# Layer-0 edge-row gathers: sharing the single-tile row loads between the SP and ACT queues

A Trainium2 kernel in Tile, reviewed for correctness before it was run.

## The reference

~~~python
import numpy as np
import jax
import jax.numpy as jnp
def _softmax(x, axis=-1):
    return jax.nn.softmax(x, axis=axis)
def _gelu(x):
    return jax.nn.gelu(x, approximate=True)
def _silu(x):
    return jax.nn.silu(x)
def _sigmoid(x):
    return jax.nn.sigmoid(x)
def _layernorm(x, axis=-1, eps=1e-05):
    m = jnp.mean(x, axis=axis, keepdims=True)
    v = jnp.var(x, axis=axis, keepdims=True)
    return (x - m) / jnp.sqrt(v + eps)
def _scatter_add(tgt, idx, src, axis=0):
    return tgt.at[idx].add(src)
def _segment_sum(src, seg, n):
    return jax.ops.segment_sum(src, seg, n)
kernel_name = 'mk_gnn_resnorm_d1_gnn_r8_859a8e'
def setup_inputs(seed: int=0):
    np.random.seed(seed)
    _w = jnp.asarray
    def _rec_inputs():
        import jax
        import jax.numpy as jnp
        _gk = jax.random.key(seed)
        x = -0.0003713 + 1 * jax.random.normal(jax.random.fold_in(_gk, 1), (12500, 128), jnp.float32)
        src = jax.random.randint(jax.random.fold_in(_gk, 2), (200000,), 0, 12500, jnp.int32)
        dst = jax.random.randint(jax.random.fold_in(_gk, 3), (200000,), 0, 12500, jnp.int32)
        _o = jnp.argsort(dst, stable=True)
        src = src[_o]
        dst = dst[_o]
        edge_type_8 = jax.random.randint(jax.random.fold_in(_gk, 12), (200000,), 0, 8, jnp.int32)
        return (x, src, dst, edge_type_8)
    x, src, dst, edge_type_8 = _rec_inputs()
    def _L0_gnn_setup():
        import jax, jax.numpy as jnp
        import numpy as np
        N_NODES = 12500
        N_EDGES = 200000
        HIDDEN = 128
        N_REL = 8
        N_BASES = 8
        N_LAYERS = 2
        def _rgcn_conv(x, src, dst, et, basis, comp, root, bias):
            W = jnp.einsum('rb,bio->rio', comp, basis)
            xw = jnp.einsum('ni,rio->nro', x, W)
            msgs = xw[src, et]
            seg = dst * N_REL + et
            summed = jax.ops.segment_sum(msgs, seg, num_segments=N_NODES * N_REL)
            cnt = jax.ops.segment_sum(jnp.ones((msgs.shape[0],), x.dtype), seg, num_segments=N_NODES * N_REL)
            mean = summed / jnp.maximum(cnt, 1.0)[:, None]
            agg = mean.reshape(N_NODES, N_REL, HIDDEN).sum(axis=1)
            return agg + x @ root + bias
        key = jax.random.key(seed)
        ks = jax.random.split(key, 8)
        x = jax.random.normal(ks[0], (N_NODES, HIDDEN), dtype=jnp.float32)
        edge_index = jax.random.randint(ks[1], (2, N_EDGES), 0, N_NODES, dtype=jnp.int64)
        edge_type = jax.random.randint(ks[2], (N_EDGES,), 0, N_REL, dtype=jnp.int64)
        s = 1.0 / np.sqrt(HIDDEN)
        basis = jax.random.normal(ks[3], (N_LAYERS, N_BASES, HIDDEN, HIDDEN), dtype=jnp.float32) * s
        comp = jax.random.normal(ks[4], (N_LAYERS, N_REL, N_BASES), dtype=jnp.float32) * (1.0 / np.sqrt(N_BASES))
        root = jax.random.normal(ks[5], (N_LAYERS, HIDDEN, HIDDEN), dtype=jnp.float32) * s
        bias = jnp.zeros((N_LAYERS, HIDDEN), dtype=jnp.float32)
        return {'x': x, 'edge_index': edge_index, 'edge_type': edge_type, 'basis': basis, 'comp': comp, 'root': root, 'bias': bias}
    _L0_gnn_all = _L0_gnn_setup()
    _L0_gnn_in = {k: v for k, v in _L0_gnn_all.items() if k in ('basis', 'comp', 'root', 'bias')}
    del _L0_gnn_all
    return {'x': x, 'src': src, 'dst': dst, 'edge_type_8': edge_type_8, 'L0_gnn_basis': _L0_gnn_in['basis'], 'L0_gnn_comp': _L0_gnn_in['comp'], 'L0_gnn_root': _L0_gnn_in['root'], 'L0_gnn_bias': _L0_gnn_in['bias']}
def reference(x, src, dst, edge_type_8, L0_gnn_basis, L0_gnn_comp, L0_gnn_root, L0_gnn_bias):
    import jax
    import jax.numpy as jnp
    def _L0_gnn_ref(x, edge_index, edge_type, basis, comp, root, bias):
        import jax, jax.numpy as jnp
        import numpy as np
        N_NODES = 12500
        N_EDGES = 200000
        HIDDEN = 128
        N_REL = 8
        N_BASES = 8
        N_LAYERS = 2
        def _rgcn_conv(x, src, dst, et, basis, comp, root, bias):
            W = jnp.einsum('rb,bio->rio', comp, basis)
            xw = jnp.einsum('ni,rio->nro', x, W)
            msgs = xw[src, et]
            seg = dst * N_REL + et
            summed = jax.ops.segment_sum(msgs, seg, num_segments=N_NODES * N_REL)
            cnt = jax.ops.segment_sum(jnp.ones((msgs.shape[0],), x.dtype), seg, num_segments=N_NODES * N_REL)
            mean = summed / jnp.maximum(cnt, 1.0)[:, None]
            agg = mean.reshape(N_NODES, N_REL, HIDDEN).sum(axis=1)
            return agg + x @ root + bias
        src, dst = (edge_index[0], edge_index[1])
        h = x
        for l in range(N_LAYERS):
            h_new = _rgcn_conv(h, src, dst, edge_type, basis[l], comp[l], root[l], bias[l])
            h_new = jax.nn.relu(h_new)
            h = h_new + h
        return h
    edge_index = jnp.stack([src, dst])
    x = _layernorm(x + _L0_gnn_ref(x, edge_index, edge_type_8, L0_gnn_basis, L0_gnn_comp, L0_gnn_root, L0_gnn_bias), axis=-1)
    return x
_drawn_inputs = setup_inputs
def setup_inputs(seed=0):
    import zlib
    import numpy as np
    out = dict(_drawn_inputs(seed))
    spreads = {'L0_gnn_bias': (0.0, 0.1)}
    factors = {}
    for name, (base, spread) in spreads.items():
        noise = np.random.default_rng([zlib.crc32(name.encode()), seed]).standard_normal(out[name].shape)
        drawn = base * np.exp(spread * noise) if base else spread * noise
        out[name] = jnp.asarray(drawn.astype(out[name].dtype))
    for name, factor in factors.items():
        out[name] = (out[name] * factor).astype(out[name].dtype)
    return out
~~~

## The kernel before

This version passed the check below.

Parts that the change does not touch are left out, as marked.

~~~python
from contextlib import ExitStack
import concourse.bass as bass
import concourse.tile as tile
from concourse import mybir
from concourse.masks import make_identity
from concourse._compat import with_exitstack
F32 = mybir.dt.float32
F16 = mybir.dt.float16
I32 = mybir.dt.int32
U8 = mybir.dt.uint8
BF16 = mybir.dt.bfloat16
AF = mybir.ActivationFunctionType
ALU = mybir.AluOpType
AX = mybir.AxisListType
PSUM = bass.MemoryType.PSUM
DRAM = bass.MemoryType.DRAM
P_MAX = 128
@with_exitstack
def general_path(
    ctx: ExitStack,
    tc: tile.TileContext,
    x: bass.AP,
# ... lines 23 to 30 left out
):
    nc = tc.nc
    P = 128
    N, D = x.shape
    E = src.shape[0]
    L, NB = basis.shape[0], basis.shape[1]
    R = comp.shape[1]
    NT = (N + P - 1) // P
    G = 4
    NACC = 2
    T = -(-E // (P * G)) * G
    NG = T // G
    FULL = E // T
    TAIL = E - FULL * T
    ROWS = NT * P * R
    SPARE = N * R + R
    assert SPARE + P <= ROWS and D == P and FULL == P - 1 and R * NT <= 1024
    const = ctx.enter_context(tc.tile_pool(name="g_const", bufs=1))
    dram = ctx.enter_context(tc.tile_pool(name="g_dram", bufs=1, space=DRAM))
    src_i = const.tile([P, T], I32, name="src_i")
    key_f = const.tile([P, T], F32, name="key_f")
    lo_h = const.tile([P, T], F16, name="lo_h")
    hk_f = const.tile([P, T], F32, name="hk_f")
    pad0 = 96
    with tc.tile_pool(name="g_edges", bufs=1) as ep:
        dst_i = ep.tile([P, T], I32, name="dst_i")
        et_i = ep.tile([P, T], I32, name="et_i")
# ... lines 58 to 62 left out
        ia = ep.tile([P, T], I32, name="ia")
        fa = ep.tile([P, T], F32, name="fa")
        etf = ep.tile([P, T], F32, name="etf")
# ... lines 66 to 70 left out
        ib = ep.tile([P, T], I32, name="ib")
        fb = ep.tile([P, T], F32, name="fb")
# ... lines 73 to 75 left out
    ident = const.tile([P, P], F32, name="ident")
    make_identity(nc, ident)
    jmp = const.tile([P, P], I32, name="jmp")
    nc.gpsimd.iota(jmp, pattern=[[1, P]], base=0, channel_multiplier=-1)
    earlier = const.tile([P, P], F32, name="earlier")
    nc.vector.tensor_scalar(earlier, jmp, 0.0, None, op0=ALU.is_lt)
    lo_io = const.tile([P, P], F16, name="lo_io")
    nc.gpsimd.iota(lo_io, pattern=[[1, P]], base=0, channel_multiplier=0,
                   allow_small_or_imprecise_dtypes=True)
    hk_io = const.tile([P, NT * R], F16, name="hk_io")
    nc.gpsimd.iota(hk_io, pattern=[[1, NT * R]], base=0, channel_multiplier=0,
                   allow_small_or_imprecise_dtypes=True)
    spare = const.tile([P, 1], F32, name="spare")
    nc.gpsimd.iota(spare, pattern=[[0, 1]], base=SPARE, channel_multiplier=1,
                   allow_small_or_imprecise_dtypes=True)
    eps = const.tile([P, 1], F32, name="eps")
    nc.vector.memset(eps, 1e-5)
    FREE = ROWS * D // P
    ZC = FREE // 14
    accs = [[dram.tile([ROWS, D], F32, name=f"acc{l}_{i}") for i in range(NACC)] for l in range(L)]
    h1_d = dram.tile([N, D], F32, name="h1_d")
# ... lines 97 to 101 left out
    w_sb = const.tile([P, L, R + 1, D], F32, name="w_sb")
    bias_sb = const.tile([P, L, D], F32, name="bias_sb")
    x_sb = const.tile([P, NT, D], F32, name="x_sb")
    h1_sb = const.tile([P, NT, D], F32, name="h1_sb")
    inv = const.tile([P, NT * R], F32, name="inv")
    idx = const.tile([P, T], I32, name="idx")
    def weights():
        with tc.tile_pool(name="g_wload", bufs=1) as wp:
            comp_sb = wp.tile([P, L * R * NB], F32, name="comp_sb")
# ... lines 111 to 114 left out
            for l in range(L):
                b_sb = wp.tile([P, NB, D], F32, name="b_sb")
# ... lines 117 to 126 left out
        NF = N // P
# ... lines 128 to 132 left out
    def edges(l, table, cnt):
        AHEAD = 3
        with ExitStack() as es:
            gp = es.enter_context(tc.tile_pool(name=f"g_gp{l}", bufs=AHEAD + 2))
            wk = es.enter_context(tc.tile_pool(name=f"g_wk{l}", bufs=2))
            pk_p = es.enter_context(tc.tile_pool(name=f"g_pk{l}", bufs=3, space=PSUM))
            pa_p = es.enter_context(tc.tile_pool(name=f"g_pa{l}", bufs=3, space=PSUM))
            rows = {}
            def gather(g):
                rows[g] = gp.tile([P, G, D], F32, name="rows")
# ... lines 143 to 149 left out
            for g in range(NG):
                ts = slice(g * G, (g + 1) * G)
                pk = pk_p.tile([P, G, P], F32, name="pk")
# ... lines 153 to 155 left out
                same = wk.tile([P, G, P], F32, name="same", bufs=3)
                nc.vector.tensor_tensor(same, pk, key_f[:, ts].unsqueeze(2).to_broadcast([P, G, P]),
                                        op=ALU.is_equal)
                if l == 0:
                    dup = wk.tile([P, G, P], F32, name="dup")
                    nc.vector.tensor_tensor(dup, same, earlier[:, None, :].to_broadcast([P, G, P]),
                                            op=ALU.mult)
                    n_dup = wk.tile([P, G], F32, name="n_dup")
                    nc.vector.tensor_reduce(n_dup, dup, axis=AX.X, op=ALU.max)
                    off = wk.tile([P, G], F32, name="off")
# ... lines 166 to 168 left out
                    lo1 = wk.tile([P, G, P], F16, name="lo1")
# ... lines 170 to 172 left out
                    hk1 = wk.tile([P, G, NT * R], F16, name="hk1")
# ... lines 174 to 183 left out
                pa = pa_p.tile([P, G, D], F32, name="pa")
                for j in range(G):
                    nc.tensor.matmul(pa[:, j, :], same[:, j, :], xg[:, j, :], start=True, stop=True)
                sums = gp.tile([P, G, D], F32, name="sums")
# ... lines 188 to 196 left out
    def nodes(l, h_sb):
        last = l == L - 1
        with ExitStack() as es:
            sp = es.enter_context(tc.tile_pool(name=f"g_sp{l}", bufs=2))
            wk = es.enter_context(tc.tile_pool(name=f"g_nw{l}", bufs=2))
            pt_p = es.enter_context(tc.tile_pool(name=f"g_pt{l}", bufs=2, space=PSUM))
            po_p = es.enter_context(tc.tile_pool(name=f"g_po{l}", bufs=2, space=PSUM))
            for nt in range(NT):
# ... lines 205 to 207 left out
                for i in range(NACC):
                    si = sp.tile([P, R * D], F32, name=f"s{i}")
# ... lines 210 to 212 left out
                diag = wk.tile([P, R, P], F32, name="diag")
# ... lines 214 to 216 left out
                mT = wk.tile([P, R + 1, P], F32, name="mT")
                for r0 in range(0, R + 1, 4):
                    r1 = min(r0 + 4, R + 1)
                    pt = pt_p.tile([P, 4, P], F32, name=f"pt{r0}", bufs=2)
# ... lines 221 to 228 left out
                po = po_p.tile([P, D], F32, name="po")
                for r in range(R + 1):
                    nc.tensor.matmul(po[:n], mT[:, r, :n], w_sb[:, l, r, :], start=(r == 0), stop=(r == R))
                y = wk.tile([P, D], F32, name="y")
                nc.vector.tensor_add(y[:n], po[:n], bias_sb[:n, l, :])
                h_new = wk.tile([P, D], F32, name="h_new") if last else h1_sb[:, nt, :]
# ... lines 235 to 239 left out
                v = wk.tile([P, D], F32, name="v")
                nc.vector.tensor_add(v[:n], h_new[:n], x_sb[:n, nt, :])
                st = wk.tile([P, nc.vector.BN_STATS_DIM], F32, name="st")
                nc.vector.bn_stats(st[:n], v[:n])
                mv = wk.tile([P, nc.vector.BN_AGGR_DIM], F32, name="mv")
                nc.vector.bn_aggr(mv[:n], st[:n])
                rs = wk.tile([P, 1], F32, name="rs")
                nc.scalar.activation(rs[:n], mv[:n, 1:2], AF.Sqrt, bias=eps[:n])
                nc.vector.reciprocal(rs[:n], rs[:n])
                o = wk.tile([P, D], F32, name="o")
                nc.vector.tensor_scalar(o[:n], v[:n], mv[:n, 0:1], rs[:n], op0=ALU.subtract, op1=ALU.mult)
                nc.scalar.dma_start(out[n0:n0 + n, :], o[:n])
    with tc.tile_pool(name="g_cntp", bufs=1, space=PSUM) as cp:
        cnt = cp.tile([P, 2, 512], F32, name="cnt")
        with tc.tile_pool(name="g_zp", bufs=1) as zp:
            zeros = zp.tile([P, ZC], F32, name="zeros")
            nc.vector.memset(zeros, 0.0)
            for l in range(L):
                zero(l, zeros)
        weights()
        edges(0, x, cnt)
        half = NT * R // 2
        for c in range(2):
            nc.vector.tensor_scalar(inv[:, c * half:(c + 1) * half], cnt[:, c, :half], 1.0, None, op0=ALU.max)
        nc.vector.reciprocal(inv, inv)
    nodes(0, x_sb)
    edges(1, h1_d, None)
    nodes(1, h1_sb)
class Plan:
    def __init__(self, tc, lanes):
        nc = tc.nc
        self.engines = {"PE": nc.tensor, "ACT": nc.scalar, "DVE": nc.vector, "POOL": nc.gpsimd, "SP": nc.sync}
        self.sems = {e: tc.alloc_semaphore(f"s_{e}") for e in self.engines}
        self.lanes = {}
        for kind, n in lanes.items():
            for i in range(n):
                self.sems[kind, i] = tc.alloc_semaphore(f"s_{kind}{i}")
            self.lanes[kind] = [n, 0]
        self.ops = []
        self.count = {p: 0 for p in self.sems}
        self.writer, self.readers = {}, {}
        self.known = {e: {} for e in self.engines}
        self.signals = {e: set() for e in self.engines}
        self.lazy = False
    def mark(self, eng):
        self.signals[eng].add(self.count[eng])
    def add(self, eng, emit, reads=(), writes=(), lane=None, n=1, after=()):
        raw, war = {}, {}
        writes = list(writes) + [c for c in reads if c[0] in self.banks]
        def need(d, op):
            proc, at = self.ops[op][0:2]
            d[proc] = max(d.get(proc, 0), at)
        me = len(self.ops)
        for c in (*reads, *after):
            if c in self.writer:
                need(raw, self.writer[c])
        for c in writes:
            if c in self.writer:
                need(raw, self.writer[c])
            for op in self.readers.get(c, ()):
                need(war, op)
        for c in reads:
            self.readers.setdefault(c, []).append(me)
        for c in writes:
            self.writer[c] = me
            self.readers[c] = []
        if lane is not None:
            k, i = self.lanes[lane]
            proc = (lane, i)
            self.lanes[lane][1] = (i + 1) % k
            if self.count[proc]:
                need(war, self.last[proc])
            step = 16 * n
        else:
            proc, step = eng, 1
            if eng == "PE":
                raw.pop(eng, None)
                war.pop(eng, None)
        known = self.known[eng]
        waits = {}
        for d, exact in ((raw, True), (war, False)):
            for p, at in d.items():
                if known.get(p, 0) >= at or waits.get(p, 0) >= at:
                    continue
                if p in self.signals and (self.lazy or not exact):
                    later = [a for a in self.signals[p] if a >= at]
                    at = min(later) if later else at
                waits[p] = max(at, waits.get(p, 0))
        for p in list(waits):
            for o in waits:
                if o != p and self.seen[o, waits[o]].get(p, 0) >= waits[p]:
                    del waits[p]
                    break
        for p, at in waits.items():
            if p in self.signals:
                self.signals[p].add(at)
            for o, a in self.seen[p, at].items():
                known[o] = max(known.get(o, 0), a)
            known[p] = max(known.get(p, 0), at)
        self.count[proc] += step
        at = self.count[proc]
        self.seen[proc, at] = dict(known)
        if lane is not None:
            self.last[proc] = me
        self.ops.append((proc, at, eng, emit, waits))
    seen = None
    last = None
    banks = ("ps", "py", "po", "pt", "ct")
    def emit(self):
        value = {e: {a: i + 1 for i, a in enumerate(sorted(s))} for e, s in self.signals.items()}
        end = max(i for i, op in enumerate(self.ops) if op[2] == "SP")
        for i, (proc, at, eng, emit, waits) in enumerate(self.ops):
            if i == end:
                self.landed(False)
            for p, a in sorted(waits.items(), key=str):
                self.engines[eng].wait_ge(self.sems[p], value[p][a] if p in value else a)
            ins = emit()
            if proc != eng:
                for x in ins if isinstance(ins, list) else [ins]:
                    x.then_inc(self.sems[proc], 16)
            elif at in value[eng]:
                ins.then_inc(self.sems[eng], 1)
    def landed(self, stores):
        for p in self.last:
            if (p[0] in ("hw", "aq")) == stores:
                self.engines["SP"].wait_ge(self.sems[p], self.count[p])
class Ring:
    def __init__(self, pool, n, shape, dtype, name):
        self.name, self.at = name, 0
        self.tiles = n if pool is None else [pool.tile(shape, dtype, name=f"{name}{i}") for i in range(n)]
    def take(self):
        i = self.at
        self.at = (i + 1) % len(self.tiles)
        return self.tiles[i], (self.name, i)
@with_exitstack
def ordered_path(
    ctx: ExitStack,
    tc: tile.TileContext,
    bad: bass.AP,
    x: bass.AP,
    src: bass.AP,
    dst: bass.AP,
    et: bass.AP,
    basis: bass.AP,
    comp: bass.AP,
    root: bass.AP,
    bias: bass.AP,
    out: bass.AP,
):
    nc = tc.nc
    P = 128
    N, D = x.shape
    E = src.shape[0]
    L, NB = basis.shape[0], basis.shape[1]
    R = comp.shape[1]
    NT = (N + P - 1) // P
    K = P // R
    T = -(-E // P)
    LAST = E - (T - 1) * P
    B = -(-T // P)
    BF = T // P
    TL = T - BF * P
    Q = 8
    NQ = -(-T // Q)
    G = 8
    NG = -(-T // G)
    GB = P // G
    HALO = 48
    C = P + 2 * HALO
    W = P + HALO
    S4 = 4
    AHEAD = 5
    CLOSE = 2
    LATE = 6
    H = R // 2
    S = 8
    GN = P * S
    NX = -(-N // GN)
    HA = 24
    FIRST = 10
    TABLE = 50
    SOLO = 50
    FLAG = 100
    SOON = 16
    DONE = NT - 4
    FULL = NQ - 4
    CAP = 32
    NW = 76
    BU = P // CAP
    NGR = NT // 3
    SIZE = [3] * (NGR - NT % 3) + [4] * (NT % 3)
    FIRST_OF = [sum(SIZE[:g]) for g in range(NGR)]
    NTL = NGR // BU
    TU = 2
    NU = NTL // TU
    GU = TU * BU
    SEG = R * NW // 2
    EVERY = 3
    TURN = 4
    LATER = NT - 6
    FROM = 1
    ROUTED = list(range(FROM + 7 * EVERY // NU + 1, 192, EVERY))
    NR = len(ROUTED)
    SORT = 96
    RC = 16
    SINGLES = [("SP", 0, range(183, NQ * Q - 80, 50)), ("SP", 1, range(95, (NQ - 4) * Q, 72))]
    SINGLE = {(l, t): (i, k) for i, (_, l, ts) in enumerate(SINGLES) for k, t in enumerate(ts)}
    LISTED = (14, NQ - 24)
    assert all(l == 0 or all(t // Q not in ROUTED and t // Q < NQ - 4 for t in ts) for _, l, ts in SINGLES)
    assert len(SINGLE) == sum(len(ts) for _, _, ts in SINGLES)
    assert D == P and R * K == P and B == BF + 1 and 1 < TL and LAST < P and BF % 4 == 0 and Q == G and N % 2 == 0
    assert ROUTED[-1] < NQ - 4 and LATER % TURN == 0 and SORT + NR + 8 < NG - 16
    assert NTL * BU == NGR and NU * TU == NTL and sum(SIZE) == NT and NGR * CAP <= 8 * P
    main = slice(HALO, HALO + P)
    const = ctx.enter_context(tc.tile_pool(name="const", bufs=1))
    dram = ctx.enter_context(tc.tile_pool(name="dram", bufs=1, space=DRAM))
    psum = ctx.enter_context(tc.tile_pool(name="psum", bufs=1, space=PSUM))
    def keep(shape, dtype, name):
        return const.tile(shape, dtype, name=name)
    y_d = dram.tile([N * R, D], F32, name="y_d")
    w_d = dram.tile([L, R * D, D], F32, name="w_d")
    idx = keep([P, B * P], I32, "idx")
    idy = keep([P, B * P], I32, "idy")
    kr = keep([P, B * P], F32, "kr")
    w = keep([P, B * P], F32, "w")
    near = keep([P, B * P], F32, "near")
    pos = keep([P, B, 2 * R], F32, "pos")
    w_sb = keep([P, L, R + 1, D], F32, "w_sb")
    bias_t = keep([P, L], F32, "bias_t")
    eps = keep([P, 1], F32, "eps")
    ones = keep([P, 1], F32, "ones")
    ident = keep([P, P], F32, "ident")
    id_h = keep([P, P], F16, "id_h")
    jmp = keep([P, P], I32, "jmp")
    iota_f = keep([P, 2 * P], F32, "iota_f")
    part = keep([P, 1], I32, "part")
    over = {}
    at = HA * P
    def early(n, dtype, name, cells):
        nonlocal at
        over[name] = (at, at + n, cells)
        at += n
        return lambda arena: arena[:, over[name][0]:over[name][1]].bitcast(dtype)
    eq_f = [early(S4 * 4 * C // 2, F16, f"eq{i}", [("eq", i, s) for s in range(S4)]) for i in range(2)]
    low_f = early(4 * C, I32, "low", ["low"])
    key_f = early(4 * C // 2, F16, "key", ["key"])
    b_f = early(L * NB * D, F32, "b_sb", [("b_sb", l) for l in range(L)])
    src_f = early(B * P, I32, "src_i", [("src", b) for b in range(B)] + [("src", BF, 1), ("pad", "src")])
    tu_f = [early(4 * P, F32, f"tu{i}", [("tu", i)] + [("tu", i, b) for b in range(4)]) for i in range(3)]
    dx_f = early(B * C, I32, "dx", [("dx", b) for b in range(B)] + [("dx", 0, n) for n in (1, 2, 3)]
                 + [("dx", BF, 1), ("pad", "dx")])
    ex_f = early(B * C, I32, "ex", [("ex", b) for b in range(B)] + [("ex", 0, n) for n in (1, 2, 3)]
                 + [("ex", BF, 1), ("pad", "ex")])
    arena = keep([P, max(at, NT * P)], F32, "arena")
    hT = arena[:, :NT * P]
    dx, ex = (f(arena).rearrange("p (b c) -> p b c", b=B) for f in (dx_f, ex_f))
    src_i = src_f(arena).rearrange("p (b c) -> p b c", b=B)
    b_sb = b_f(arena).rearrange("p (l c) -> p l c", l=L)
    key = key_f(arena).rearrange("p (b c) -> p b c", b=4)
    low = low_f(arena).rearrange("p (b c) -> p b c", b=4)
    turns = Ring(None, [f(arena).rearrange("p (b c) -> p b c", b=4) for f in tu_f], None, None, "tu")
    eqs = Ring(None, [f(arena).rearrange("p (s b c) -> p s b c", s=S4, b=4) for f in eq_f], None, None, "eq")
    def h_cells(j):
        return [("h", j)] + [c for a, b, cells in over.values() if a < (j + 1) * P and b > j * P for c in cells]
    room = [NT * P]
    room_c = [c for a, b, cells in over.values() if b > NT * P for c in cells]
    def later_on(n):
        room[0] += n
        assert room[0] <= at
        return arena[:, room[0] - n:room[0]]
    free_at = max(b for n, (a, b, _) in over.items() if n.startswith("tu"))
    free_c = [c for a, b, cells in over.values() if b > free_at for c in cells]
    sort_from, sort_c = free_at, []
    def part_of(n, *cell):
        nonlocal free_at
        free_at += n
        assert free_at <= at
        sort_c.append(cell)
        return arena[:, free_at - n:free_at], cell
    NV = NR * Q
    grp_b = part_of(NV // 2, "grp")
    val_b = part_of(NV * 3, "val")
    oh_b = [part_of((Q + 1) * NGR // 2, "oh", i) for i in range(3)]
    run1_b = part_of((Q + 2) * NGR // 2, "run1")
    run2_b = [part_of(Q * NGR // 2, "run2", i) for i in range(2)]
    fl_b = [part_of(16, "fl", i) for i in range(2)]
    v_at = free_at
    v_b = [part_of(Q * 3 * CAP // 2, "v", i) for i in range(2)]
    h_at = free_at
    left_hot_b = [part_of(Q * P // 2, "left_hot", i) for i in range(2)]
    j_b = part_of(Q * CAP // 2, "j")
    count_b = part_of(Q * NGR, "count")
    rank_b, lv_b, top_b = part_of(Q, "rank"), part_of(Q, "lv"), part_of(Q, "top")
    lo_b = [part_of(CAP // 2, "lo", i) for i in range(2)]
    sc_b = [part_of(2 * CAP, "sc", i) for i in range(2)]
    tri_b, one_b = part_of(P // 2, "tri"), part_of(P // 2, "one")
    zero_b = part_of(P, "zero")
    kept_from = free_at
    left_b, idl_b, wl_b, nodes_b = (part_of(n, c) for n, c in ((4 * NR, "left"), (NR, "idl"), (NR, "wl"), (4, "nodes")))
    ta_b, tb_b = (arena[:, v_at:v_at + NV], "ta"), (arena[:, h_at:h_at + NV], "tb")
    assert NV <= 2 * (Q * 3 * CAP // 2) and NV <= Q * P and NR >= 4
    room_c += sort_c
    comp_sb = keep([P, L * R * NB], F32, "comp_sb")
    first = keep([P, B], F32, "first")
    mine = keep([P, GB], F32, "mine")
    base = keep([P, B, GB // 2, 2], F32, "base")
    small = {n: keep([P, 1], t, n) for n, t in (
        ("nb_i", I32), ("nb_n", F32), ("p_in", I32), ("p_inf", F32), ("p_g", I32), ("p_gf", F32),
        ("p_r", I32), ("p_rf", F32), ("p_b", I32), ("p_bf", F32))}
    pick = keep([P, NB + K], F32, "pick")
    mix = keep([P, L * R], F32, "mix")
    mixer = keep([P, L * R, K], F32, "mixer")
    sel = keep([P, G, K], F32, "sel")
    spread = keep([P, B, GB], F32, "spread")
    rows_r = Ring(const, AHEAD + 2, [P, Q, D], F32, "rows")
    dm_t = keep([P, 2, Q * 2 * P], F32, "dm")
    sT_r = Ring(const, 2, [P, R, G, K], F32, "sT")
    pl_r = Ring(const, 3, [P, 2 * P], F32, "pl")
    ys_r = Ring(const, 4, [P, D], F32, "ys")
    carry_r = Ring(const, 2, [P, P], F32, "carry")
    id_k = keep([P, P], F32, "id_k")
    id_r = keep([P, P], F32, "id_r")
    nfirst = keep([P, B], F32, "nfirst")
    yr_r = Ring(const, 2, [P, R, D], F32, "y_row")
    xg_r = Ring(const, 2, [P, S, D], F32, "x_g")
    wide_r = Ring(const, 2, [P, GN], F32, "wide")
    st_r = Ring(const, 2, [P, S, nc.vector.BN_STATS_DIM + nc.vector.BN_AGGR_DIM + 1], F32, "st")
    bank = psum.tile([P, 4 * P], I32, name="cols")
    cols = bank[:, :P].bitcast(F16)
    key_p = bank[:, P:P + 2 * W].bitcast(F16).rearrange("p (b c) -> p b c", b=4)
    s_b = [(psum.tile([P, 4, P], F32, name=f"s{i}"), ("ps", i)) for i in range(2)]
    y_full = (psum.tile([P, 4, P], F32, name="y"), ("py", 0))
    y_b = [(y_full[0][:, 0, :], y_full[1])]
    po_b = [(psum.tile([P, 4, P], F32, name=f"po{i}"), ("po", i)) for i in range(2)]
    pt_b = (psum.tile([P, 4, P], F32, name="pt"), ("pt", 0))
    ct_b = (psum.tile([P, 4, P], F32, name="ct"), ("ct", 0))
    y_b.append((ct_b[0][:, 0, :], ct_b[1]))
    fails = keep([P, B + 6], F32, "fails")
    fix = keep([P, 3], F32, "fix")
    fix_i = keep([P, 1], I32, "fix_i")
    real = keep([P, B], F32, "real")
    part_f = keep([P, 1], F32, "part_f")
    span = keep([P, B], F32, "span")
    lsp = keep([P, 2], F32, "lsp")
    off = keep([P, B], F32, "off")
    o2 = keep([P, B], F32, "o2")
    nb_f = keep([1, 1], F32, "nb_f")
    hw_b = {e: [keep([P, D], F32, f"hw_{e}{i}") for i in range(2)] for e in {e: 0 for e, _, _ in SINGLES}}
    offs = [keep([P, len(ts)], I32, f"off{i}") for i, (_, _, ts) in enumerate(SINGLES)]
    off_d = [dram.tile([len(ts), P], I32, name=f"off_d{i}") for i, (_, _, ts) in enumerate(SINGLES)]
    by = {"SP": nc.sync, "ACT": nc.scalar}
    regs = {e: [by[e].alloc_register(f"row_{e}{i}") for i in range(RC)] for e in hw_b}
    plan = Plan(tc, {"hw": 8, "aq": 4, "gq": 4, "sr": 8, "ar": 8})
    plan.seen, plan.last = {}, {}
    def vec(emit, reads=(), writes=()):
        plan.add("DVE", emit, reads, writes)
    def act(emit, reads=(), writes=()):
        plan.add("ACT", emit, reads, writes)
    def pe(emit, reads=(), writes=()):
        plan.add("PE", emit, reads, writes)
    def pool(emit, reads=(), writes=()):
        plan.add("POOL", emit, reads, writes)
    def load(out_t, in_t, reads=(), writes=(), q="SP"):
        e = nc.sync if q == "SP" else nc.scalar
        plan.add(q, lambda: e.dma_start(out_t, in_t), reads, writes, lane="hw" if q == "SP" else "aq")
    def copy(out_t, in_t, reads, writes):
        act(lambda: nc.scalar.activation(out_t, in_t, AF.Copy), reads, writes)
    def vcopy(out_t, in_t, reads, writes):
        vec(lambda: nc.vector.tensor_copy(out_t, in_t), reads, writes)
    def in_turn(emits):
        def emit():
            for e in emits:
                last = e()
            return last
        return emit
    rows_g = {}
    def floats(t, n):
        return t[:, n * P:(n + 1) * P]
    mixer_f = mixer.rearrange("p m k -> p (m k)")
    fix_rows, fix_dm = jmp.bitcast(F32), mixer_f
    fix_rows_c, fix_dm_c = ["jmp"], ["mixer"]
    y_done = [("y_d", j) for j in range(NT - 2)] + [("y_d", j, k) for j in (NT - 2, NT - 1) for k in (0, 1)]
    def single_lists(l):
        for i, (_, at_l, ts) in enumerate(SINGLES):
            if at_l != l:
                continue
            ids, name = (idx, "idx") if l == 0 else (idy, "idy")
            n = len(ts)
            blocks_i = range(ts.start // P, ts[-1] // P + 1)
            picked = ids[:, ts.start:ts.start + n * ts.step].rearrange("p (n k) -> p n k", k=ts.step)[:, :, 0]
            vec(lambda i=i, picked=picked: nc.vector.tensor_single_scalar(
                offs[i], picked, 9, op=ALU.logical_shift_left),
                [(name, b) for b in blocks_i], [("offs", i)])
            plan.mark("DVE")
            load(bass.AP(tensor=off_d[i].tensor, offset=off_d[i].offset, ap=[[1, P], [P, n], [1, 1]]),
                 offs[i].unsqueeze(2), [("offs", i)], [("off", i)])
    def single_rows(l, o):
        for i, (e, at_l, ts) in enumerate(SINGLES):
            if at_l != l:
                continue
            t8 = (x if l == 0 else y_d).bitcast(U8)
            for k, t in enumerate(ts):
                for c in range(P // RC):
                    if (t - ts.step - 2 * Q + c * ts.step * RC // P) // Q != o:
                        continue
                    b = hw_b[e][k % 2].bitcast(U8)
# ... lines 646 to 651 left out
                    plan.add(e, emit, [("off", i)] + (y_done if l else []), [("hw_" + e, k % 2, c)],
                             lane="sr" if e == "SP" else "ar", n=RC)
    def single(l, t):
        if (l, t) not in SINGLE:
            return None
        i, k = SINGLE[l, t]
        e = SINGLES[i][0]
        return hw_b[e][k % 2], [("hw_" + e, k % 2, c) for c in range(P // RC)]
    def singles_in(l, i0, i1):
        return [single(l, i) for i in range(i0, i1) if (l, i) in SINGLE]
    def gather(l, q):
        if q >= NQ:
            return
        if l == 1 and q in ROUTED:
# ... lines 666 to 694 left out
        i0, n = q * Q, in_quad(q)
        after = [("done", l)] if q >= NQ - LATE else []
        if q == NQ - 2:
            for h in range(2):
                plan.add("POOL", some(i0 + h * 4, i0 + h * 4 + 4), reads, [cell + (h,)], lane="gq", n=4, after=after)
        elif l == 1 and q == NQ - 1:
            for i in range(n):
                plan.add("POOL", some(i0 + i, i0 + i + 1), reads, [cell + (i,)], lane="gq", n=1, after=after)
# ... lines 703 to 713 left out
    def gathers(l, o):
        if o + AHEAD < NQ - LATE:
            gather(l, o + AHEAD)
        elif NQ - LATE <= o + CLOSE < NQ:
            gather(l, o + CLOSE)
        return o + CLOSE == NQ - 1
    def mixers():
        for op, val, a, f in ((ALU.logical_shift_right, 4, "p_b", "p_bf"), (ALU.bitwise_and, K - 1, "p_r", "p_rf")):
# ... lines 722 to 752 left out
    def load_ends(b0, b1):
        for q, a, t, nm in (("ACT", dst, dx, "dx"), ("SP", et, ex, "ex")):
            load(t[:, b0:min(b1, BF), :], blocks(a, b0, min(b1, BF), -HALO, P + HALO), [],
                 [(nm, b) for b in range(b0, min(b1, BF))], q)
# ... lines 757 to 762 left out
    def start():
        for q, t in (("SP", 0), ("ACT", Q // 2)):
            load(idx[:, t:t + Q // 2], bass.AP(tensor=src.tensor, offset=src.offset + t * P,
                                               ap=[[1, P], [P, Q // 2], [1, 1]]), [], [("idx0", t)], q)
# ... lines 767 to 777 left out
        vec(lambda: nc.vector.tensor_scalar(ident, jmp, 0.0, None, op0=ALU.is_equal), ["jmp"], ["ident"])
        for q, a, t, nm in (("ACT", dst, dx, "dx"), ("SP", et, ex, "ex")):
            load(t[0:1, 0, HALO:], rows(a, 0, 1, 0, P + HALO), [], [(nm, 0, 1)], q)
            load(t[1:113, 0, :], rows(a, 1, 112, -HALO, P + HALO), [], [(nm, 0, 2)], q)
# ... lines 782 to 1066 left out
    def onehot(l, q, g=None):
        if l == 1 and q < FULL and q not in ROUTED:
# ... lines 1069 to 1074 left out
            return
        if q >= NQ and (g is None or g < 0):
            return
        if l == 1 and q in ROUTED:
# ... lines 1079 to 1087 left out
        emits, reads, cells = [], ["cols"], []
        if q < NQ:
            if l == 0:
                t = dm_t[:, q % 4 // 2, :].rearrange("p (b t c) -> p b t c", b=2, t=Q)[:, q % 2]
# ... lines 1092 to 1318 left out
    lo_d = dram.tile([NR, NGR, CAP], F16, name="lo_d")
    sc_d = dram.tile([NR, 2, NGR * CAP], F32, name="sc_d")
# ... lines 1321 to 1499 left out
    HC = 3 * GU * CAP + sum(n > 3 for n in SIZE) * CAP
# ... lines 1501 to 1784 left out
    def add_rows(q, k, opens, last, between_last=None):
# ... lines 1786 to 1794 left out
        def some(i0, i1):
# ... lines 1796 to 1802 left out
            return emit
        if q == NQ - 2:
            for h in range(2):
                pe(some(4 * h, 4 * h + 4), [c + (h,)] + dc + more, [ac, ("done", 1)])
        elif q == NQ - 1:
            m = rows_of(k)
            assert opens and last and k == NT - 1
# ... lines 1810 to 1831 left out
    def last_norm(i):
# ... lines 1833 to 1838 left out
        A, M = nc.vector.BN_STATS_DIM, nc.vector.BN_AGGR_DIM
# ... lines 1840 to 1850 left out
        def scale():
            vec(lambda: nc.vector.tensor_scalar(z, y, t[:, A:A + 1], t[:, A + M:], op0=ALU.subtract, op1=ALU.mult),
                [sc + (i, 1), sc + (i, 3), bc, xc], [xc + (i,)])
            load(out[j * P:j * P + p, :], z, [xc + (i,)], [("out", NX - 1, i)], ("SP", "ACT")[i])
        return turn, stats, one_by, scale
    def norm(n):
# ... lines 1857 to 1860 left out
        A, M = nc.vector.BN_STATS_DIM, nc.vector.BN_AGGR_DIM
# ... lines 1862 to 1890 left out
        def store():
            cut = p // 16 * 16
            for q, p0, p1 in (("SP", 0, cut), ("ACT", cut, p)):
                if p1 > p0:
                    load(in_rows(out, n)[p0:p1], xt[p0:p1, :k, :].rearrange("p s d -> p (s d)"), [xc + (0,)],
# ... lines 1896 to 1901 left out
    def load_flag():
        engines = {"PE": mybir.EngineType.PE, "ACT": mybir.EngineType.Activation, "DVE": mybir.EngineType.DVE,
                   "POOL": mybir.EngineType.Pool, "SP": mybir.EngineType.SP}
        def emit():
            _, (plan.redo,) = nc.values_load_multi_w_load_instructions(
                bad, engines=list(engines.values()), min_val=0, max_val=P_MAX)
        for e in engines:
            plan.add(e, emit if e == "SP" else lambda: None, ["bad"])
    def run(gen, n):
        for _ in range(n):
# ... lines 1912 to 1988 left out
    for o in range(NG - 3):
        if o + CLOSE == NQ - 2:
            gather(0, NQ - 1)
        gathers(0, o)
        means(o)
# ... lines 1994 to 2085 left out
    placed(g - 3)
    onehot(0, NQ, g - 2)
    product(g - 2)
    take_product(g - 2)
# ... lines 2090 to 2092 left out
    placed(g - 2)
    onehot(0, NQ, g)
    onehot(0, NQ, g - 1)
    product(g)
    take_product(g)
# ... lines 2098 to 2126 left out
    def opened_by(q):
        return q == 0 or sup(q - 1) != sup(q), q == NQ - 1 or sup(q + 1) != sup(q)
    for q in range(NQ):
        near_end = q >= FULL
        if q == FLAG:
# ... lines 2132 to 2137 left out
        if opens:
            acc[k] = acc_b[k % 2]
        if q == NQ - 1:
            last_st = st_r.take()
            turn, stats, one_by, scale = zip(*(last_norm(i) for i in range(2)))
# ... lines 2143 to 2152 left out
            break
        if q == NQ - 2:
            first_sums()
        if q == 0:
# ... lines 2157 to 2171 left out
        onehot(1, q + 2)
        if sup(q + 2) != sup(q + 1) and q + 2 < NQ:
            open_block(sup(q + 2))
        route(q, 2)
        if todo:
            todo.pop(0)()
        for i in range(2):
# ... lines 2179 to 2186 left out
            ending.clear()
            if q == NQ - 2:
                if i == 0:
                    add, close_it, carry_on = finish(1, k, True)
# ... lines 2191 to 2216 left out
):
    nc = tc.nc
    flag = ctx.enter_context(tc.tile_pool(name="flag", bufs=1))
    bad = flag.tile([1, 1], I32, name="bad")
    plan = ordered_path(tc, bad, x, src, dst, et, basis, comp, root, bias, out)
    every = [mybir.EngineType.PE, mybir.EngineType.Activation, mybir.EngineType.DVE, mybir.EngineType.Pool,
             mybir.EngineType.SP]
    tc.mark_branch_hint_location("redo", "LikelyTaken", every)
    with tc.tile_critical(sync_engine=mybir.EngineType.Pool):
# ... lines 2226 to 2232 left out
_INS = ["x", "src", "dst", "edge_type_8", "L0_gnn_basis", "L0_gnn_comp", "L0_gnn_root", "L0_gnn_bias"]
_OUTS = [((12500, 128), "float32")]
def kernel(**inputs):
# ... lines 2236 to 2242 left out
    for name in _INS:
        a = _np.ascontiguousarray(inputs[name])
        arrays[f"in_{name}_dram"] = a
        args.append(nc.dram_tensor(f"in_{name}_dram", a.shape, _mybir.dt.from_np(a.dtype), kind="ExternalInput").ap())
    for i, (shape, dtype) in enumerate(_OUTS):
        dt = _mybir.dt.from_np(_np.dtype(dtype))
        args.append(nc.dram_tensor(f"out_{i}_dram", shape, dt, kind="ExternalOutput").ap())
# ... lines 2250 to 2255 left out
~~~

## The change

Most edge rows are gathered by POOL with indirect DMAs. A few edge tiles per layer are instead fetched row by row, with register-held offsets, from a hardware DMA queue. The change adds a third list so that ACT also fetches 21 layer-0 tiles, every 64th from tile 188, which takes more work off POOL. It reuses the existing machinery: an offset list in DRAM, two row buffers per engine, sixteen row registers and the "ar" semaphore lanes.

~~~diff
--- before.py
+++ after.py
@@ -441,9 +441,10 @@
     ROUTED = list(range(FROM + 7 * EVERY // NU + 1, 192, EVERY))
     NR = len(ROUTED)
     SORT = 96
     RC = 16
-    SINGLES = [("SP", 0, range(183, NQ * Q - 80, 50)), ("SP", 1, range(95, (NQ - 4) * Q, 72))]
+    SINGLES = [("SP", 0, range(183, NQ * Q - 80, 50)), ("SP", 1, range(95, (NQ - 4) * Q, 72)),
+               ("ACT", 0, range(188, NQ * Q - 80, 64))]
     SINGLE = {(l, t): (i, k) for i, (_, l, ts) in enumerate(SINGLES) for k, t in enumerate(ts)}
     LISTED = (14, NQ - 24)
     assert all(l == 0 or all(t // Q not in ROUTED and t // Q < NQ - 4 for t in ts) for _, l, ts in SINGLES)
     assert len(SINGLE) == sum(len(ts) for _, _, ts in SINGLES)
~~~

## The check

The check is the build for the chip, then a run in the instruction-level simulator with its race detector on. The run must end, and the outputs must be finite and agree with the reference within bounds. The ways it can end:

A. it passes
B. a data race: two accesses to the same memory (SBUF, PSUM or DRAM) that nothing orders, a PSUM bank conflict among them
C. a semaphore race: a wait that different increments can meet, or an increment or clear that is not ordered with a wait and can change what the wait sees
D. deadlock or hang: instructions wait on each other for ever, whether the build finds the cycle, the simulator stops, or the run times out
E. NaN or inf turns up in an output or on the way
F. wrong values: finite, but they differ from the reference by more than the check allows
G. a read of memory that was never written or still holds another tile's data, or an access out of bounds
H. the build refuses the kernel: no space, an operand or instruction that the hardware rules do not allow, or a check of the builder such as low-precision accumulation
I. the chip stops the program with an error

## The review, before the run

**Sizes.** T = 1563, NQ = 196 and NQ·Q = 1568. The old layer-0 list is 183, 233, …, 1483 (27 tiles). The new list is 188, 252, …, 1468 (21 tiles).

**Safe: key collisions.** Old layer-0 tiles are all odd and new ones all even, so `len(SINGLE) == sum(...)` holds. The ROUTED assert constrains only layer 1.

**Safe: the strided slice.** `ids[:, ts.start:ts.start + n * ts.step]` ends at 188 + 21·64 = 1532, inside the 1664 columns of `idx`. Blocks 1 to 11 are read, the same as for the old list.

**Safe: buffer reuse.** `hw_b["ACT"][k % 2]` returns two tiles later, 16 groups on, while the load leads its use by about 10. The plan also records WAR on `("hw_ACT", k % 2, c)`.

**Safe: semaphores.** The "ar" lanes exist. Each op adds 16·RC = 256 through 16 DMAs. A lane is reused only after waiting for its previous op. 168 ops over 8 lanes reach 5376 each. `landed(False)` covers these lanes.

**Safe: deadlock.** Every wait names an earlier op of one list that is emitted in order, so no cycle can arise.

**Probably safe: two singles in one group.** Groups 47 (380, 383), 79 (633, 636) and 135 (1083, 1084) now hold one tile from each list. `singles_in` returns a list, but the counting of the remaining gathers is not shown.

**Doubtful: space.** The change adds 2·512 bytes plus an `offs` tile of about 96 bytes per partition. The visible `keep` tiles already sum to about 213 KB, with the arena at 19072 words. The Trainium skill's "SBUF — State Buffer" page gives 224 KiB active and about 208 KiB after the descriptor scratch. The old version built, so the real limit here must be larger. The margin is not visible.

**Least trusted: when the first chunk is issued.** `single_rows` issues chunk c in the group `(t - ts.step - 2 * Q + c * ts.step * RC // P) // Q`.

- Old list, t = 183, step 50, c = 0: (183 − 50 − 16) // 8 = 117 // 8 = 14.
- New list, t = 188, step 64, c = 0: (188 − 64 − 16) // 8 = 108 // 8 = 13. Chunk 1 falls in group 14.

`LISTED = (14, NQ - 24)` most plausibly fixes the group at which `single_lists(0)` computes `offs` and stores it to `off_d`. The call is not shown, but the old list's first chunk falls exactly on 14. The new list's longer step moves its first chunk one group ahead of that store. A start of at least 14·8 + 64 + 16 = 192 would have been needed.

The plan does not protect this. In `Plan.add`, a read creates a wait only under `if c in self.writer:`. In group 13 `("off", 2)` has no writer, so the ACT op gets no RAW wait. It loads its sixteen row registers from `off_d[2]` before anything has been stored there.

The later store is ordered after this read as a WAR, so the likely report is not a race. It is a read of unwritten DRAM, or a row DMA whose garbage register offset leaves `x`. If the hidden loop instead skips rows before group 14, partitions 0 to 15 of the first ACT buffer are never written. The product for tile 188 then reads them, which is the same class of fault.

No assert ties the start of a list to `LISTED`. The new entry passes only if the list store really happens before group 13.

**Numerics.** Offsets of at most 12499·512 are small and the loads are fp32 row copies, so nothing changes there.

Chances: A 13%, B 3%, C 1%, D 2%, E 2%, F 4%, G 64%, H 10%, I 1%.

Forecast: G

## The result

The version read memory that it had not written, or went out of bounds.

~~~text
RuntimeError: Attempt to read data for DRAM tensor off_d2_161 accessed memory that's uninitialized
~~~

## The repair

A later version passed the same check. Against the failing version:

~~~diff
--- before.py
+++ after.py
@@ -437,19 +437,19 @@
     EVERY = 3
     TURN = 4
     LATER = NT - 6
     FROM = 1
     ROUTED = list(range(FROM + 7 * EVERY // NU + 1, 192, EVERY))
     NR = len(ROUTED)
     SORT = 96
     RC = 16
     SINGLES = [("SP", 0, range(183, NQ * Q - 80, 50)), ("SP", 1, range(95, (NQ - 4) * Q, 72)),
-               ("ACT", 0, range(188, NQ * Q - 80, 64))]
+               ("ACT", 0, range(204, NQ * Q - 80, 64))]
     SINGLE = {(l, t): (i, k) for i, (_, l, ts) in enumerate(SINGLES) for k, t in enumerate(ts)}
     LISTED = (14, NQ - 24)
     assert all(l == 0 or all(t // Q not in ROUTED and t // Q < NQ - 4 for t in ts) for _, l, ts in SINGLES)
     assert len(SINGLE) == sum(len(ts) for _, _, ts in SINGLES)
     assert D == P and R * K == P and B == BF + 1 and 1 < TL and LAST < P and BF % 4 == 0 and Q == G and N % 2 == 0
     assert ROUTED[-1] < NQ - 4 and LATER % TURN == 0 and SORT + NR + 8 < NG - 16
     assert NTL * BU == NGR and NU * TU == NTL and sum(SIZE) == NT and NGR * CAP <= 8 * P
     main = slice(HALO, HALO + P)
     const = ctx.enter_context(tc.tile_pool(name="const", bufs=1))
~~~

## Why

The message names `off_d2_161`, which is `off_d[2]`, the DRAM list of row offsets for the third `SINGLES` entry. That is the entry the change added, so the fault lies between the store into `off_d[2]` and the first read of it.

The store is in `single_lists(0)`. DVE shifts the picked indices into `offs[i]`, then `load(...)` writes all n·P elements of `off_d[i]` and claims the cell `("off", i)`. The reads are in `single_rows`, which issues chunk c of tile t in group

`(t - ts.step - 2 * Q + c * ts.step * RC // P) // Q`.

With Q = 8, RC = 16 and P = 128:

- SP list: t = 183, step 50, chunk 0 gives (183 − 50 − 16) // 8 = 117 // 8 = 14.
- New ACT list: t = 188, step 64, chunk 0 gives (188 − 64 − 16) // 8 = 108 // 8 = 13.
- At step 64 each further chunk adds 8, so tile 188's chunks fall in groups 13 to 20.
- The list's next tile, 252, begins at 172 // 8 = 21.

Exactly one chunk of the list, chunk 0 of tile 188, is therefore issued before group 14. `LISTED = (14, NQ - 24)` agrees with the lists being stored in time for group 14. The old version passed with its first read there.

Nothing in the plan catches the inversion. `Plan.add` makes a wait for a read only under `if c in self.writer:`. In group 13 the cell `("off", 2)` has no writer, so the ACT op gets no wait on the store and raises no complaint. When the store is added later, the read stands in `self.readers` and the store is ordered after it. The two accesses are thus ordered, but in the wrong order. This fits a report of uninitialized memory rather than of a race.

The repair changes one number, `range(188, ...)` to `range(204, ...)`. Chunk 0 now falls in (204 − 64 − 16) // 8 = 124 // 8 = 15, and the chunks run through group 22, all after the store. The list still has 21 tiles, now 204 to 1484. The step, the store, the buffers and the lanes are unchanged, so the store's shape and the ACT queue are ruled out as causes. The other lines of the repair's hunk are context.

The repair is a real cure for this list: the rows now use stored offsets. It adds no guard, so another start or step could repeat the fault. An assert that every layer-0 list has `(ts.start - ts.step - 2 * Q) // Q >= LISTED[0]` would catch that, provided the lists are stored before the reads of group `LISTED[0]`; that is not run.

The repaired version also answers the question of two singles in one group. Tiles 332 and 333, 780 and 783, 1036 and 1033, and 1484 and 1483 share groups 41, 97, 129 and 185, and the check passed.

The evidence does not settle the exact point at which `single_lists(0)` is called. It must come after the group-13 reads and before the group-14 reads of the SP list. Whether a start of 192 (group 14) would be enough for the ACT list is likely by that reasoning, but not run.

## On a chip

Yes, there would be harm: no wait on the store precedes the group-13 read, so sixteen row loads would take whatever `off_d[2]` held as byte offsets into `x`, giving wrong rows for tile 188 unless those bytes happened to be right. If an offset led to an invalid address, the DMA could abort, which the Trainium skill's page "Debugging Trainium Hangs" gives as a cause of a DMA that never completes. The missing wait rests on the code; no chip run is shown.

## The review in hindsight

The forecast was right, and so was the cause. The deciding step was to evaluate the issue-group formula for both lists, "117 // 8 = 14" against "108 // 8 = 13", and to set the result beside `LISTED = (14, NQ - 24)`. Reading `Plan.add` then showed that a read planned before its writer gets no wait, and that the later store would be ordered after it. This made G more likely than B.

One caution carried more weight than the runs bear out. The space estimate led to 10% for H, but this version reached a data read and the repaired one, with SBUF tiles of the same sizes, passed. The review itself had noted that its sum already exceeded the quoted limit for a version that built, so the sum could not measure the margin.

The stated bound of 192 follows from the formula and remains not run.

## What to carry to other kernels

When a new entry joins a table that drives a software pipeline, compute the trip at which its first prefetch is issued and compare it with the trip at which its input list is produced. A longer step can move the prefetch earlier even if the first tile comes later: here 188 with step 64 started one group before 183 with step 50. A dependency tracker that looks only at writers already recorded gives no wait to a read planned before its write, so the order in which operations are added needs its own check.
